# State-space token generation, two attention layers and a routed expert layer

A Trainium2 kernel in raw Bass, and a series of changes to it. Each change is traced through the code, then its result is given.

VectorE and GpSimd build complex powers for a diagonal state-space generator, TensorE multiplies them into `bank5` and `bank6`, and ScalarE copies the tokens to `xs_sb`, from which they are stored to `x_seq` and loaded back into `rows`. Two attention layers follow, the first causal with rotary turning and head norms, the second not; queries and keys are split into bfloat16 parts, transposed, and scored in rounds over the batch. The tokens are then routed, scattered into `x_sorted` by expert, and run through the expert matmuls in 24 slot tiles. Each engine has its own instruction stream, and named semaphores with hand-counted thresholds order every hand-over. The buffers of the `tok` phase and the `att` phase are taken from the same SBUF space one after the other, so waits also keep a later phase off bytes that an earlier one still uses.

## The inputs

The reference program's inputs, by name, type and shape:

~~~text
x: float32 [8, 256, 64, 2]
cls_tok: float32 [1, 1, 256]
L0_tok_log_dt: float32 [256]
L0_tok_inv_A_real: float32 [256, 64]
L0_tok_A_imag: float32 [256, 64]
L0_tok_B_ri: float32 [256, 64, 2]
L0_attn_W_kqv: float32 [768, 256]
L0_attn_W_proj: float32 [256, 256]
L0_attn_q_norm_w: float32 [16]
L0_attn_k_norm_w: float32 [16]
L0_ffn_ln1_g: float32 [256]
L0_ffn_ln1_b: float32 [256]
L0_ffn_ln2_g: float32 [256]
L0_ffn_ln2_b: float32 [256]
L0_ffn_wq: float32 [256, 256]
L0_ffn_bq: float32 [256]
L0_ffn_wk: float32 [256, 256]
L0_ffn_bk: float32 [256]
L0_ffn_wv: float32 [256, 256]
L0_ffn_bv: float32 [256]
L0_ffn_wo: float32 [256, 256]
L0_ffn_bo: float32 [256]
L0_ffn_gate_w: float32 [256, 8]
L0_ffn_gate_b: float32 [8]
L0_ffn_w1: float32 [8, 256, 1024]
L0_ffn_b1: float32 [8, 1024]
L0_ffn_w2: float32 [8, 1024, 256]
L0_ffn_b2: float32 [8, 256]
~~~

## The kernel

This version passes the check below. Parts that the changes do not touch are left out, as marked.

~~~python
from contextlib import ExitStack
import numpy as np
import concourse.bass as bass
from concourse import mybir
F32 = mybir.dt.float32
BF16 = mybir.dt.bfloat16
I32 = mybir.dt.int32
U32 = mybir.dt.uint32
ALU = mybir.AluOpType
ACT = mybir.ActivationFunctionType
AX = mybir.AxisListType.X
P = 128
B = 8
SEQ = 256
T = SEQ + 1
C = 256
HEADS = 16
D = C // HEADS
NS = 64
KC = C // P
TILES = 2 + B * SEQ // P
PARTS = 6
KS = PARTS * D
GROUPS = HEADS // 4
E = 8
F = 1024
FC = F // P
SLOT_TILES = 24
SLOTS = SLOT_TILES * P
ROW = 2 * C + 1
NEG = -1.0e30
NO_ROW = 1 << 20
AB, AA = 64, 4
CH = 4
EXP_MIN, EXP_MAX = -87.3, 88.7
ROUND = 1.5 * 2.0 ** 23
LN2_HIGH = 355.0 / 512
LN2_LOW = float(np.log(2)) - LN2_HIGH
HC = 32
def constants():
    p = np.arange(P)
    cols = {}
    cols["ident"] = np.eye(P)
    cols["before"] = (p[:, None] < p[None, :]) * 1.0
    cols["ones"] = np.ones((P, P))
    inv_freq = (1.0 / 10000.0 ** (np.arange(0, D, 2, dtype=np.float32) / np.float32(D))).astype(np.float32)
    pos = np.stack([np.zeros(P), 1 + p, 1 + P + p], 1).astype(np.float32)
    ang = (pos[:, :, None] * inv_freq).astype(np.float32)
    cos, sin = np.cos(ang), np.sin(ang)
    cols["cos"] = np.concatenate([cos, cos], -1).reshape(P, -1)
    cols["sin"] = np.concatenate([-sin, sin], -1).reshape(P, -1)
    h = np.arange(HEADS)
    own = np.zeros((P, HEADS, D))
    own[:HEADS] = (h[:, None] == h[None, :])[:, :, None]
    cols["own"] = own.reshape(P, -1)
    valid = np.ones((P, TILES))
    valid[B:, 0] = 0
    valid[:, 1] = 0
    cols["valid"] = valid
    cols["prefer"] = np.tile(E - np.arange(E), (P, TILES))
    cols["full"] = np.tile(P * np.arange(TILES - 1), (P, E))
    cols["tile_no"] = np.tile(np.repeat(np.arange(SLOT_TILES), E), (P, 1))
    restart = np.ones((P, E, TILES))
    restart[:, :, 0] = 0
    cols["restart"] = restart.reshape(P, -1)
    at, off = {}, 0
    for k, v in cols.items():
        at[k] = (off, v.shape[1])
        off += v.shape[1]
    table = np.concatenate(list(cols.values()), 1).astype(np.float32)
    halfs = {}
    halfs["identb"] = np.eye(P)
    halfs["mask_q"] = np.where(p[None, :] > p[:, None], NEG, 0.0)
    halfs["mask_k"] = np.where(p[:, None] > p[None, :], NEG, 0.0)
    selc = np.zeros((P, HEADS))
    for part in range(3):
        selc[32 * part + h, h] = 1
    halfs["selc"] = selc
    halfs["sel"] = np.repeat(selc[:, :, None], P, 2).reshape(P, -1)
    atb, off = {}, 0
    for k, v in halfs.items():
        atb[k] = (off, v.shape[1])
        off += v.shape[1]
    tableb = np.concatenate(list(halfs.values()), 1).astype(np.float32)
    out_row = np.full((P, TILES), NO_ROW)
    out_row[:B, 0] = np.arange(B) * T
    for b in range(B):
        for j in range(2):
            out_row[:, 2 + 2 * b + j] = b * T + 1 + j * P + p
    return table, at, tableb, atb, out_row.astype(np.int32)
def after(eng, semaphore, value):
    if not (isinstance(value, int) and value <= 0):
        eng.wait_ge(semaphore, value)
def col(x, n=1):
    return slice(x, x + n) if isinstance(x, int) else bass.ds(x, n)
# ... lines 96 to 106 left out
def bass_vit_tower(nc, A, out, at, atb, n_table, n_tableb):
    ctx = ExitStack()
    with ctx:
        def sb(name, shape, dt=F32, where=None):
            return (where or ctx).enter_context(nc.sbuf_tensor(name, shape, dt))
        def sem(name):
            return ctx.enter_context(nc.semaphore(name))
        psT = ctx.enter_context(nc.psum_tensor("psT", [P, 4, 512], F32))
        bank4 = ctx.enter_context(nc.psum_tensor("bank4", [P, 512], F32))
        bank5 = ctx.enter_context(nc.psum_tensor("bank5", [P, 512], F32))
        bank6 = ctx.enter_context(nc.psum_tensor("bank6", [P, 512], F32))
        bank7 = ctx.enter_context(nc.psum_tensor("bank7", [P, 512], F32))
        x_seq = nc.dram_tensor("x_seq", [B, SEQ, C], F32, kind="Internal").ap()
        v_cls = [nc.dram_tensor(f"v_cls{n}", [B, C], F32, kind="Internal").ap() for n in range(2)]
        x_sorted = nc.dram_tensor("x_sorted", [SLOTS, ROW], F32, kind="Internal").ap()
# ... lines 122 to 132 left out
        def tab(name, parts=P):
            o, n = at[name]
            return table[0:parts, o:o + n]
        ident = tab("ident")
        tok = ExitStack()
        zin = sb("zin", [P, 5, P], F32, tok)
        cin = sb("cin", [P, 2, B, P], F32, tok)
        zp = sb("zp", [P, 2, 8, P], F32, tok)
        zn = sb("zn", [P, 6, P], F32, tok)
        hre = [sb(f"hre{n}", [P, HC, AB], F32, tok) for n in range(2)]
        him = [sb(f"him{n}", [P, HC, AB], F32, tok) for n in range(2)]
        gre = [sb(f"gre{n}", [P, HC, AA, B], F32, tok) for n in range(2)]
        gim = [sb(f"gim{n}", [P, HC, AA, B], F32, tok) for n in range(2)]
        t1 = sb("t1", [P, HC * 32], F32, tok)
        t2 = sb("t2", [P, HC * 32], F32, tok)
        t3 = [sb(f"t3{n}", [P, HC * 32], F32, tok) for n in range(2)]
        t4 = sb("t4", [P, HC * 32], F32, tok)
        xs_sb = sb("xs_sb", [P, 2, CH, 8, AB], F32, tok)
        zt = t1[:, :].rearrange("p (k r) -> p k r", k=8)
        pad = rows[:, 2, :]
        tok.close()
        att = ExitStack()
        tableb = sb("tableb", [P, n_tableb], BF16, att)
        def tabb(name, parts=P):
            o, n = atb[name]
            return tableb[0:parts, o:o + n]
        identb = tabb("identb")
        wqkv = sb("wqkv", [P, KC, 3 * C], F32, att)
        wout = sb("wout", [P, KC, C], F32, att)
        vecs = sb("vecs", [P, 3 * C + 2 * C], F32, att)
        QT = [sb(f"QT{n}", [KS, HEADS, T], BF16, att) for n in range(2)]
        KT = [sb(f"KT{n}", [KS, HEADS, T], BF16, att) for n in range(2)]
        QTc = sb("QTc", [KS, HEADS, B], BF16, att)
        KTc = sb("KTc", [KS, HEADS, B], BF16, att)
        QZ = sb("QZ", [KS, HEADS, 31], BF16, att)
        KZ = sb("KZ", [KS, HEADS, 31], BF16, att)
        VA = [sb(f"VA{n}", [P, 2, HEADS, 32], F32, att) for n in range(2)]
        VC = sb("VC", [HEADS, B, D], F32, att)
        VB = sb("VB", [P, HEADS, 32], F32, att)
        NM = sb("NM", [P, 2, HEADS], F32, att)
        NR = sb("NR", [P, 2, HEADS], F32, att)
        MS = sb("MS", [P, 2, 3, 32], BF16, att)
        NMC = sb("NMC", [HEADS, 1], F32, att)
        NRC = sb("NRC", [HEADS, 1], F32, att)
        MC = sb("MC", [HEADS, 1], BF16, att)
        M3 = [sb(f"M3{n}", [KS, T], BF16, att) for n in range(2)]
        EC = sb("EC", [P, T], F32, att)
# ... lines 180 to 199 left out
        NPT = 8
        PT = [sb(f"PT{n}", [P, 2, T], F32, att) for n in range(NPT)]
        OT = sb("OT", [P, GROUPS, T], F32, att)
        OTc = sb("OTc", [P, GROUPS, B], F32, att)
        RZ = sb("RZ", [P, HEADS], F32, att)
        ON = sb("ON", [P, 2, C], F32, att)
        ONT = sb("ONT", [P, 4, P], F32, att)
# ... lines 207 to 212 left out
        GP = 3
# ... lines 214 to 228 left out
        exr = sb("exr", [P, SLOT_TILES], F32, moe)
        ex = sb("ex", [P, SLOT_TILES], I32, moe)
        XB = 4
        xst = [rows[:, n, :] for n in range(XB)]
        yo = [rows[:, 4 + n // 2, (n % 2) * C:(n % 2 + 1) * C] for n in range(XB)]
        midT = [rows[:, 6 + 2 * n:8 + 2 * n, 0:512].rearrange(
            "p t (k q) -> p t k q", q=P) for n in range(2)]
        w1s = [rows[:, 10 + 4 * n:14 + 4 * n, 0:512] for n in range(2)]
        xT = [sb(f"xT{n}", [P, KC, P], F32, moe) for n in range(2)]
        in_tab = sem("in_tab"); in_z = sem("in_z"); in_cls = sem("in_cls")
        in_ln = sem("in_ln"); in_w1 = sem("in_w1"); in_w2 = sem("in_w2"); in_moe = sem("in_moe"); in_tabb = sem("in_tabb")
        filled = sem("filled"); pad_stored = sem("pad_stored")
        z_step = sem("z_step")
        h_one = sem("h_one")
        dve_step = sem("dve_step"); pool_step = sem("pool_step")
        x_ps = sem("x_ps"); x_sb = sem("x_sb"); x_stored = [sem(f"x_stored{n}") for n in range(2)]; x_loaded = sem("x_loaded")
        cleared = sem("cleared"); z_done = sem("z_done"); zi_done = sem("zi_done")
        layers = []
        for name, causal in (("a", True), ("b", False)):
            L = Layer(name, causal)
            L.in_w = sem(name + "_in_w"); L.in_vec = sem(name + "_in_vec"); L.stat = sem(name + "_stat")
            L.mv = sem(name + "_mv"); L.rstd = sem(name + "_rstd"); L.hn = sem(name + "_hn")
            L.hnT_ps = sem(name + "_hnT_ps"); L.hnT = sem(name + "_hnT"); L.kq_ps = sem(name + "_kq_ps")
            L.qk = sem(name + "_qk"); L.v_ps = sem(name + "_v_ps"); L.v = sem(name + "_v"); L.va = sem(name + "_va")
            L.parts = sem(name + "_parts"); L.rest = sem(name + "_rest")
            L.kt_ps = sem(name + "_kt_ps"); L.qt_ps = sem(name + "_qt_ps"); L.kt = sem(name + "_kt")
            L.qt = sem(name + "_qt"); L.cls = sem(name + "_cls"); L.col0 = sem(name + "_col0")
            L.sq_ps = sem(name + "_sq_ps")
            L.mx = sem(name + "_mx"); L.ms = sem(name + "_ms"); L.scq_ps = sem(name + "_scq_ps")
            L.mc = sem(name + "_mc"); L.m3_ps = sem(name + "_m3_ps"); L.m3 = sem(name + "_m3")
            L.sck_ps = sem(name + "_sck_ps"); L.ec = sem(name + "_ec"); L.vb = sem(name + "_vb")
            L.st_ps = sem(name + "_st_ps"); L.exp = sem(name + "_exp"); L.pv = sem(name + "_pv")
            L.ot_raw = sem(name + "_ot_raw"); L.to_ps = sem(name + "_to_ps"); L.on = sem(name + "_on")
# ... lines 262 to 264 left out
            if causal:
                L.rc = sem(name + "_rc"); L.turn = sem(name + "_turn"); L.root = sem(name + "_root")
            else:
                L.ck_ps = sem(name + "_ck_ps"); L.ck = sem(name + "_ck")
# ... lines 269 to 282 left out
        def settle(eng):
            eng.sem_inc(passed, 1)
# ... lines 285 to 293 left out
        def load_rows(eng, n):
            eng.wait_ge(x_stored[n], 16 * 4 * AA)
            eng.dma_start(rows[:, 2:TILES, C:2 * C].rearrange("p (c j) f -> p c j f", j=2)[:, :, n, :],
                          x_seq[:, n * P:(n + 1) * P, :].rearrange("c p f -> p c f")).then_inc(x_loaded, 16)
        block = ctx.enter_context(nc.Block())
        @block.sync
        def _(sp):
            sp.dma_start(zin[:, :, :], A["z_in"]).then_inc(in_z, 16)
            sp.dma_start(cin[:, :, :, :], A["c_in"]).then_inc(in_z, 16)
            sp.dma_start(table[:, :], A["table"]).then_inc(in_tab, 16)
            sp.wait_ge(filled, 3)
            for n in range(SLOT_TILES):
                sp.dma_start(x_sorted[n * P:(n + 1) * P, :], pad).then_inc(pad_stored, 16)
            sp.wait_ge(pad_stored, 16 * SLOT_TILES)
            sp.dma_start(rows_i[:, :, 2 * C:ROW], A["out_row"].unsqueeze(2), allow_slow_non_contiguous=True).then_inc(in_cls, 16)
            sp.dma_start(rows[0:B, 0, C:2 * C], A["cls"]).then_inc(in_cls, 16)
            sp.dma_start(lnv[:, :], A["lnv"]).then_inc(in_ln, 16)
            sp.dma_start(gate_in[:, :, :], A["gate_w"].rearrange("(k p) e -> p k e", p=P)).then_inc(in_ln, 16)
            for e in range(E):
                sp.dma_start(w1a[:, e, :], A["w1"][e, 0:P, :]).then_inc(in_w1, 16)
            sp.wait_ge(z_done, CH)
            sp.wait_ge(zi_done, CH)
            sp.dma_start(tableb[:, :], A["tableb"]).then_inc(in_tabb, 16)
            for n, L in enumerate(layers):
                if n:
                    sp.wait_ge(layers[0].h, B + 1)
                sp.dma_start(wqkv[:, :, :], A["wqkv"][n].rearrange("(k p) f -> p k f", p=P)).then_inc(L.in_w, 16)
                sp.dma_start(wout[:, :, :], A["wout"][n].rearrange("(k p) f -> p k f", p=P)).then_inc(L.in_w, 16)
                sp.dma_start(vecs[:, :], A["vecs"][n]).then_inc(L.in_vec, 16)
                if n == 0:
                    store_rows(sp, 0)
                    load_rows(sp, 0)
                sp.wait_ge(L.v, 1)
                sp.dma_start(v_cls[n].rearrange("b (h d) -> b h d", d=D), vt[0:B, 0, :].rearrange("p (h d) -> p h d", d=D)).then_inc(L.v_out, 16)
                sp.wait_ge(L.v_out, 16)
                sp.dma_start(VC[:, :, :], v_cls[n].rearrange("b (h d) -> h b d", d=D)).then_inc(L.vc, 16)
            L = layers[1]
            sp.wait_ge(L.h, B + 1)
            sp.wait_ge(L.otc, B)
            sp.dma_start(b1t[:, :, :], A["b1t"]).then_inc(in_moe, 16)
            sp.dma_start(b2r[:, :, :], A["b2r"]).then_inc(in_moe, 16)
            for e in range(E):
                sp.dma_start(w1b[:, e, :], A["w1"][e, P:C, :]).then_inc(in_w1, 16)
            for e in range(E):
                sp.dma_start(w2[:, e, :, :], A["w2"][e].rearrange("(k p) f -> p k f", p=P)).then_inc(in_w2, 16)
            sp.wait_ge(sorted_out, 16 * (TILES - 1))
            for n in range(XB):
                sp.dma_start(xst[n], x_sorted[n * P:(n + 1) * P, :]).then_inc(m_x[n], 16)
            with sp.Fori(1, SLOT_TILES // XB) as m:
                for n in range(XB):
                    sp.wait_ge(m_out[n], 16 * m)
                    sp.dma_start(xst[n], x_sorted[bass.ds((XB * m + n) * P, P), :]).then_inc(m_x[n], 16)
        def bank(n):
            return {4: bank4, 5: bank5, 6: bank6, 7: bank7}[n]
        def tile_x(c, j):
            return rows[:, col(2 * c + j), C:2 * C].rearrange("p o f -> p (o f)")
        def tile_n(c, j):
            return rows[:, col(2 * c + j), 0:C].rearrange("p o f -> p (o f)")
        def q_from(L, i):
            return 1 + i * P if L.causal else 0
        def score_ps(L, h, j):
            if L.causal:
                return bank(5 + h % 2)[:, j * (1 + P):j * (1 + P) + 1 + (j + 1) * P]
            return bank(5 + h % 2)[:, j * SEQ:(j + 1) * SEQ]
        def score_t_ps(L, h, i):
            if L.causal:
                return psT[:, h % 4, i * SEQ:i * SEQ + SEQ - i * P]
            return psT[:, 2 * (h % 2) + i, 0:T]
        def weights(L, h, i):
            if L.causal:
                return PT[h % NPT][:, :, :].rearrange("p i q -> p (i q)")[:, i * SEQ:i * SEQ + SEQ - i * P]
            return PT[h % NPT][:, i, 0:T]
# ... lines 366 to 373 left out
        def expert_of(eng, s):
            return eng.value_load(ex[0:1, col(s)], min_val=0, max_val=E - 1)
# ... lines 376 to 513 left out
        def pe_round(pe, L, k, buf, value=True, score=True, front=True, back=True):
            if value:
                pe.wait_ge(L.v, min(k + 2, B + 1) if isinstance(k, int) else k + 2)
                if not L.causal:
                    pe.wait_ge(L.ck, k)
# ... lines 519 to 570 left out
        def score_heads(h):
            return range(max(h - 4, 0) * 8 // 5 if h < 14 else HEADS, min(max(h - 3, 0) * 8 // 5, HEADS))
# ... lines 573 to 582 left out
        def pe_attention(pe, L):
            pe.wait_ge(L.in_w, 32)
            pe.wait_ge(in_tabb, 16)
            pe.wait_ge(cleared, 9)
# ... lines 587 to 649 left out
        def pe_expert_tile(pe, m, n):
            s = XB * m + n
            if not (isinstance(s, int) and s == SLOT_TILES - 1):
                pe_sorted_turn(pe, m + (n + 1) // XB, (n + 1) % XB)
            pe_hidden(pe, s, n)
            if not (isinstance(s, int) and s == 0):
                pe_result(pe, s - 1, (n - 1) % XB)
        def pe_experts(pe):
            pe.wait_ge(r_ex, 1)
            pe.wait_ge(r_slot, 1)
            pe.wait_ge(in_w1, 32 * E)
            pe.wait_ge(in_w2, 16 * E)
            pe_sorted_turn(pe, 0, 0)
            expert_tiles(pe, pe_expert_tile)
            pe_result(pe, SLOT_TILES - 1, XB - 1)
        def heads_of(y, kq):
            return y[:, :, kq * C:(kq + 1) * C].rearrange("p j (h d) -> p j h d", d=D)
        def act_tokens(act, L, c):
            act.wait_ge(L.hnT_ps, c + 1)
            act.activation(hnT[:, :, :].rearrange("p k q -> p (k q)"), bank7[:, :], ACT.Copy).then_inc(L.hnT, 1)
        def act_keys_queries(act, L, c, j):
            if L.causal:
                act.wait_ge(L.kq_ps, 2 * c + j + 1)
                if j == 0:
                    after(act, L.turn, 14 * c)
                act.activation(qk[:, j, :], bank7[:, :], ACT.Copy).then_inc(L.qk, 1)
        def act_v(act, L, c):
            if L.causal:
                act.wait_ge(L.v_ps, c + 1)
                after(act, L.va, c)
                if isinstance(c, int) and c == 1:
                    act.wait_ge(L.v_out, 16)
                act.activation(vt[:, :, :].rearrange("p j f -> p (j f)"), bank7[:, :], ACT.Copy).then_inc(L.v, 1)
        def act_square(act, L, c):
            if L.causal:
                act.wait_ge(L.turn, 14 * c + 3)
                act.activation(yb[:, :, :], ya[:, :, :], ACT.Square).then_inc(L.root, 1)
        def act_root(act, L, c):
            if L.causal:
                act.wait_ge(L.turn, 14 * c + 5)
                act.activation(root0[:, :], msq[:, :], ACT.Ln).then_inc(L.root, 1)
                act.wait_ge(L.root, 3 * c + 2)
                act.activation(root0[:, :], root0[:, :], ACT.Exp, scale=-0.5).then_inc(L.root, 1)
        def act_high(act, L, c, kq):
            if kq == 0:
                act.wait_ge(L.turn if L.causal else L.qk, 14 * c + 14 if L.causal else 2 * c + 2)
                after(act, L.kt_ps, 4 * c)
                after(act, L.qt_ps, 4 * c)
                if L.causal and isinstance(c, int) and c == 0:
                    act.wait_ge(x_loaded, 32)
            st = (KSt, QSt)[kq]
            act.activation(st[:, :, :, 0, :], heads_of(ya if L.causal else qk, kq), ACT.Copy).then_inc(L.parts, 1)
        def act_mid(act, L, c, kq):
            st = (KSt, QSt)[kq]
            act.wait_ge(L.rest, 8 * c + kq + 1)
            act.activation(st[:, :, :, 3 if kq == 0 else 1, :], heads_of(yb, kq), ACT.Copy).then_inc(L.parts, 1)
        def act_stacks(act, L, c, buf, steps=range(4)):
            for s in steps:
                j, h0 = s // 2, 8 * (s % 2)
                act.wait_ge(L.kt_ps, 4 * c + s + 1)
                if s == 0:
                    after(act, L.st_ps, HEADS * (c - 2))
                    if isinstance(c, int) and c == 2:
                        act.wait_ge(L.cls, 2)
                act.activation(KT[buf][:, h0:h0 + 8, 1 + j * P:1 + (j + 1) * P],
                               bank5[:, :].bitcast(BF16)[0:KS, :].rearrange("p (h q) -> p h q", q=P),
                               ACT.Copy).then_inc(L.kt, 1)
        def act_maxima(act, L, c, buf):
            act.wait_ge(L.m3_ps, c)
            after(act, L.st_ps, HEADS * (c - 2))
            act.activation(M3[buf][:, 1:T], bank6[:, :].bitcast(BF16)[0:KS, 0:SEQ], ACT.Copy).then_inc(L.m3, 1)
# ... lines 721 to 735 left out
        def act_onT(act, L, c):
            act.wait_ge(L.onT_ps, c)
            act.activation(ONT[:, :, :].rearrange("p k q -> p (k q)"), bank7[:, :], ACT.Copy).then_inc(L.onT, 1)
# ... lines 739 to 751 left out
        def act_round(act, L, k, buf, value=True, score=True, front=True, back=True):
            if value:
                act.wait_ge(L.sck_ps, k)
                after(act, L.pv, GROUPS * (k - 1))
                act.activation(EC[0:HEADS, :], bank7[0:HEADS, 0:T], ACT.Exp).then_inc(L.ec, 1)
            for h in range(HEADS):
                if value:
# ... lines 759 to 805 left out
        def tok_operands(q, kind, width, k):
            def pick(ap):
                return ap.rearrange("p (j q g) -> p j q g", j=4, q=4)[:, :, q, :]
            G, H = (gre[q % 2], gim[q % 2]), (hre[q % 2], him[q % 2])
# ... lines 810 to 817 left out
                def rows_of(t, lo):
                    return t[:, :, :, :].rearrange("p (j g) a c -> p j g (a c)", j=4)[:, :, :, lo:lo + w]
# ... lines 820 to 824 left out
                def rows_of(t, lo):
                    return t[:, :, :].rearrange("p (j g) b -> p j g b", j=4)[:, :, :, lo:lo + w]
# ... lines 827 to 829 left out
            return x, y, o, lambda t: t[:, 0:HC * w].rearrange("p (j g b) -> p j g b", j=4, g=8)
        def dve_norm_stats(dve, c, x, stat, mv, s_stat, s_mv):
            settle(dve)
            for j in range(2):
                dve.bn_stats(stat[:, j, :], x(j)).then_inc(s_stat, 1)
            dve.wait_ge(s_stat, 2 * c + 2)
            settle(dve)
            for j in range(2):
                dve.bn_aggr(mv[:, j, :], stat[:, j, :]).then_inc(s_mv, 1)
        def dve_norm_out(dve, c, x, o, mv, rstd, s_rstd, s_out):
            dve.wait_ge(s_rstd, 2 * c + 2)
            for j in range(2):
                dve.tensor_scalar(o(j), x(j), mv[:, j, 0:1], rstd[:, j, :], ALU.subtract, ALU.mult).then_inc(s_out, 1)
        def dve_stats(dve, L, c):
            if L.causal:
# ... lines 845 to 853 left out
        def dve_norm(dve, L, c):
            after(dve, L.hnT_ps, c)
            x = tile_x if L.causal else tile_n
            dve_norm_out(dve, c, lambda j: x(c, j), lambda j: hn[:, j, :], mv, rstd, L.rstd, L.hn)
# ... lines 858 to 871 left out
        def rope_table(name, c, d0, d1):
            first = 0 if isinstance(c, int) and c == 0 else 1
            t = tab(name).rearrange("p (k d) -> p k d", d=D)[:, first:first + 2, d0:d1]
            return over(t, 2, 2 * HEADS)
        def by_head(t):
            return t[:, :, :].rearrange("p j (h d) -> p j h d", d=D)
        def dve_turn(dve, L, c):
            if L.causal:
                dve.wait_ge(L.qk, 2 * c + 2)
                after(dve, L.rest, 8 * c)
                q, o, E2 = by_head(qk), by_head(yb), D // 2
                dve.tensor_tensor(o[:, :, :, 0:E2], q[:, :, :, E2:D], rope_table("sin", c, 0, E2), ALU.mult).then_inc(L.turn, 1)
                dve.tensor_tensor(o[:, :, :, E2:D], q[:, :, :, 0:E2], rope_table("sin", c, E2, D), ALU.mult).then_inc(L.turn, 1)
        def dve_squares(dve, L, c):
            if L.causal:
                dve.wait_ge(L.root, 3 * c + 1)
                dve.tensor_reduce(ss[:, :], yb[:, :, :].rearrange("p j (h d) -> p (j h) d", d=D), AX, ALU.add).then_inc(L.turn, 1)
                dve.wait_ge(L.turn, 14 * c + 4)
                dve.tensor_scalar(msq[:, :], ss[:, :], 1.0 / D, 1e-18, ALU.mult, ALU.max).then_inc(L.turn, 1)
        def dve_scale(dve, L, c):
            if L.causal:
                k = 14 * c
                dve.wait_ge(L.root, 3 * c + 3)
                dve.tensor_tensor(tmp[:, :], root0[:, :], root0[:, :], ALU.mult).then_inc(L.turn, 1)
                dve.wait_ge(L.turn, k + 6)
                dve.tensor_tensor(tmp[:, :], tmp[:, :], msq[:, :], ALU.mult).then_inc(L.turn, 1)
                dve.wait_ge(L.turn, k + 7)
                dve.tensor_scalar(tmp[:, :], tmp[:, :], -0.5, 1.5, ALU.mult, ALU.add).then_inc(L.turn, 1)
                dve.wait_ge(L.turn, k + 8)
                dve.tensor_tensor(tmp[:, :], tmp[:, :], root0[:, :], ALU.mult).then_inc(L.turn, 1)
                dve.wait_ge(L.turn, k + 9)
                dve.scalar_tensor_tensor(tmp[:, :], ss[:, :], 1.0 / D, tmp[:, :], ALU.mult, ALU.mult).then_inc(L.turn, 1)
                dve.wait_ge(L.turn, k + 10)
                dve.tensor_scalar(tmp[:, :], tmp[:, :], 1e-6, None, ALU.add).then_inc(L.turn, 1)
                dve.wait_ge(L.turn, k + 11)
                dve.reciprocal(ss[:, :], tmp[:, :]).then_inc(L.turn, 1)
                dve.wait_ge(L.turn, k + 12)
                dve.tensor_tensor(yb[:, :, :].rearrange("p j (h d) -> p (j h) d", d=D),
                                  ya[:, :, :].rearrange("p j (h d) -> p (j h) d", d=D),
                                  over(ss[:, :], 2, D), ALU.mult).then_inc(L.turn, 1)
        def dve_rest(dve, L, c, kq):
            y, st = ya if L.causal else qk, (KSt, QSt)[kq]
            dve.wait_ge(L.parts, 4 * c + kq + 1)
            if L.causal:
                dve.wait_ge(L.turn, 14 * c + 14)
            dve.tensor_tensor(heads_of(yb, kq), heads_of(y, kq), st[:, :, :, 0, :], ALU.subtract).then_inc(L.rest, 1)
        def dve_low(dve, L, c):
            k = 8 * c
            for kq, st in ((0, KSt), (1, QSt)):
                dve.wait_ge(L.parts, 4 * c + 2 + kq + 1)
                dve.wait_ge(L.rest, k + kq + 1)
                dve.tensor_tensor(st[:, :, :, 5 if kq == 0 else 2, :], heads_of(yb, kq),
                                  st[:, :, :, 3 if kq == 0 else 1, :], ALU.subtract).then_inc(L.rest, 1)
            dve.tensor_copy(KSt[:, :, :, 1:3, :].rearrange("p j h a d -> p (j h) a d"),
                            over(KSt[:, :, :, 0, :].rearrange("p j h d -> p (j h) d"), 2, 2)).then_inc(L.rest, 1)
# ... lines 927 to 939 left out
        def dve_max(dve, L, c, h):
            dve.wait_ge(L.sq_ps, 32 * (c - 1) + 2 * h + 2)
            if L.causal:
                for j in range(2):
                    dve.tensor_reduce(NM[:, j, h:h + 1], score_ps(L, h, j), AX, ALU.max, negate=True).then_inc(L.mx, 1)
            else:
                dve.tensor_reduce(NM[:, :, h:h + 1], bank(5 + h % 2)[:, :].rearrange("p (j q) -> p j q", j=2),
                                  AX, ALU.max, negate=True).then_inc(L.mx, 2)
        def dve_maxima(dve, L, c):
            dve.wait_ge(L.mx, 32 * c)
            after(dve, L.m3_ps, c - 1)
            if not L.causal:
                dve.wait_ge(L.ck_ps, c)
                dve.scalar_tensor_tensor(NM[:, :, :], bank7[:, 0:2 * HEADS].rearrange("p (j h) -> p j h", j=2), -1.0,
                                         NM[:, :, :], ALU.mult, ALU.min).then_inc(L.ck, 1)
                dve.wait_ge(L.ck, c)
            ms = [MS[:, :, k, 0:HEADS] for k in range(3)]
            dve.tensor_copy(ms[0], NM[:, :, :]).then_inc(L.ms, 1)
            dve.wait_ge(L.ms, 4 * (c - 1) + 1)
            dve.tensor_tensor(NR[:, :, :], NM[:, :, :], ms[0], ALU.subtract).then_inc(L.ms, 1)
            dve.wait_ge(L.ms, 4 * (c - 1) + 2)
            dve.tensor_copy(ms[1], NR[:, :, :]).then_inc(L.ms, 1)
            dve.wait_ge(L.ms, 4 * (c - 1) + 3)
            dve.tensor_tensor(ms[2], NR[:, :, :], ms[1], ALU.subtract).then_inc(L.ms, 1)
        def dve_class_maxima(dve, L, c, buf):
            n = 1 if L.causal else T
            dve.wait_ge(L.scq_ps, c)
            after(dve, L.st_ps, HEADS * (c - 2))
            k = 6 * (c - 1)
            dve.tensor_reduce(NMC[:, :], bank5[0:HEADS, 0:n], AX, ALU.max, negate=True).then_inc(L.mc, 1)
            dve.wait_ge(L.mc, k + 1)
            dve.tensor_copy(M3[buf][0:HEADS, 0:1], NMC[:, :]).then_inc(L.mc, 1)
            dve.wait_ge(L.mc, k + 2)
            dve.tensor_tensor(NRC[:, :], NMC[:, :], M3[buf][0:HEADS, 0:1], ALU.subtract).then_inc(L.mc, 1)
            dve.wait_ge(L.mc, k + 3)
            dve.tensor_copy(MC[:, :], NRC[:, :]).then_inc(L.mc, 1)
            dve.wait_ge(L.mc, k + 4)
            dve.tensor_copy(M3[buf][32:32 + HEADS, 0:1], MC[:, :]).then_inc(L.mc, 1)
            dve.tensor_tensor(M3[buf][64:64 + HEADS, 0:1], NRC[:, :], MC[:, :], ALU.subtract).then_inc(L.mc, 1)
        def dve_out(dve, L, c, j, parts=P):
            n = 4 * (c - 1) + 2 * j
# ... lines 981 to 1049 left out
                    dve_second_out(dve, L, k - 2)
                if score and h == 13:
                    dve_maxima(dve, L, k + 1)
                if score and h == 14:
                    dve_class_maxima(dve, L, k + 1, 1 - buf)
                if front and h in (L.s_high + 1, L.s_high + 2):
                    dve_rest(dve, L, k + 2, h - L.s_high - 1)
                if front and h == 15:
                    dve_low(dve, L, k + 2)
        def dve_attention(dve, L):
            dve.wait_ge(L.in_vec, 16)
            if not L.causal:
                dve.wait_ge(L.in_w, 32)
                dve.tensor_scalar(wqkv[:, :, C:2 * C], wqkv[:, :, C:2 * C], D ** -0.5, None, ALU.mult).then_inc(cleared, 1)
            dve.tensor_scalar(vecs[:, C:2 * C], vecs[:, C:2 * C], D ** -0.5, None, ALU.mult).then_inc(cleared, 1)
            dve.wait_ge(cleared, 13 if L.causal else 15)
            for c in range(2):
                if c == 1 and L.causal:
                    dve.wait_ge(x_loaded, 32)
                dve_front(dve, L, c)
            rounds(dve, L, dve_round)
            dve_out(dve, L, B + 1, 0, parts=B)
            dve.wait_ge(L.pj_ps, B + 1)
            o = C if L.causal else 0
            dve.tensor_tensor(rows[0:B, 0, o:o + C], rows[0:B, 0, o:o + C], bank7[0:B, 0:C], ALU.add).then_inc(L.h, 1)
            dve.wait_ge(L.h, B + 1)
            dve_second(dve, L, B)
            dve_second_out(dve, L, B)
        def dve_routing(dve):
# ... lines 1079 to 1116 left out
            step(dve.tensor_reduce(exr[:, :], exf[:, :, :], AX, ALU.add))
            dve.tensor_scalar(ex[:, :], exr[:, :], float(E - 1), None, ALU.min).then_inc(r_ex, 1)
            dve.wait_ge(r_ex, 1)
        def dve_result(dve, s, n):
# ... lines 1121 to 1126 left out
        def dve_expert_tile(dve, m, n):
# ... lines 1128 to 1130 left out
            for k in range(FC):
                if k % 4 == 0:
                    dve.wait_ge(m_midT_ps, 2 * s + k // 4 + 1)
                dve.tensor_scalar(midT[n % 2][:, k // 4, k % 4, :], psT[:, 2 * (n % 2) + k // 4, (k % 4) * P:(k % 4 + 1) * P],
                                  b1t[:, bass.ds(e, 1), k], 0.0, ALU.add, ALU.max).then_inc(m_midT, 1)
            if not (isinstance(s, int) and s == 0):
                dve_result(dve, s - 1, (n - 1) % XB)
# ... lines 1138 to 1141 left out
        def root(pool, c, ve, mv, half, rstd, s_mv, s_rstd, eps):
            pool.wait_ge(s_mv, 2 * c + 2)
            settle(pool)
            pool.tensor_scalar(ve[:, :, :], mv[:, :, 1:2], eps, None, ALU.add).then_inc(s_rstd, 1)
            pool.wait_ge(s_rstd, 2 * c + 1)
            pool.tensor_tensor(rstd[:, :, :], ve[:, :, :], half.unsqueeze(2), ALU.pow).then_inc(s_rstd, 1)
# ... lines 1148 to 1158 left out
        def pool_turn(pool, L, c):
            if L.causal:
                pool.wait_ge(L.qk, 2 * c + 2)
                after(pool, L.rest, 8 * c)
                after(pool, L.parts, 4 * c)
                pool.tensor_tensor(by_head(ya), by_head(qk), rope_table("cos", c, 0, D), ALU.mult).then_inc(L.rc, 1)
                pool.wait_ge(L.turn, 14 * c + 2)
                pool.wait_ge(L.rc, c + 1)
                settle(pool)
                pool.tensor_tensor(ya[:, :, :], ya[:, :, :], yb[:, :, :], ALU.add).then_inc(L.turn, 1)
                pool.wait_ge(L.turn, 14 * c + 13)
                settle(pool)
                pool.tensor_tensor(ya[:, :, :], yb[:, :, :], over(vecs[:, 0:2 * C], 1, 2), ALU.mult).then_inc(L.turn, 1)
        def pool_values(pool, L, c, buf):
            pool.wait_ge(L.v, c + 1)
# ... lines 1174 to 1226 left out
        def pool_attention(pool, L):
            pool.wait_ge(L.in_vec, 16)
            pool.wait_ge(cleared, 13 if L.causal else 15)
            pool.wait_ge(in_ln, 32)
# ... lines 1231 to 1246 left out
        def pool_scatter(pool):
# ... lines 1248 to 1251 left out
            for t in range(TILES):
                if t != 1:
                    n = B if t == 0 else P
                    pool.indirect_dma_start(out=x_sorted, out_offset=bass.IndirectOffsetOnAxis(ap=slot[0:n, t:t + 1], axis=0),
                                            in_=rows[0:n, t, :], in_offset=None).then_inc(sorted_out, 16)
            with pool.Fori(0, SLOT_TILES // XB) as m:
                for n in range(XB):
# ... lines 1259 to 1268 left out
        def _(pe):
            pe.wait_ge(in_tab, 16)
            for q in range(CH):
                pe.wait_ge(z_done, q + 1)
                pe.wait_ge(zi_done, q + 1)
                for n in range(2):
                    ps = bank5 if n == 0 else bank6
                    if q:
                        pe.wait_ge(x_sb, 2 * (q - 1) + n + 1)
                    v = ps[:, :].rearrange("p (g b) -> p g b", b=AB)
                    lo, hi = n * 64, n * 64 + 64
                    for g in range(8):
                        for part, (gg, hh) in enumerate(((gre, hre), (gim, him))):
                            for j in range(4):
                                r = 8 * j + g
                                mm = pe.matmul(v[32 * j:32 * j + 32, g, :],
                                               gg[q % 2][lo:hi, r, :, :].rearrange("p a c -> p (a c)"),
                                               hh[q % 2][lo:hi, r, :], start=(part == 0), stop=(part == 1),
                                               skip_group_check=True)
                    mm.then_inc(x_ps, 1)
            for L in layers:
                pe_attention(pe, L)
            pe_routing(pe)
            pe_experts(pe)
        @block.scalar
        def _(act):
            for q in range(CH):
                for n in range(2):
                    act.wait_ge(x_ps, 2 * q + n + 1)
                    act.activation(xs_sb[:, n, q, :, :].rearrange("p g b -> p (g b)"),
                                   (bank5 if n == 0 else bank6)[:, :], ACT.Copy).then_inc(x_sb, 1)
            store_rows(act, 1)
            load_rows(act, 1)
            for L in layers:
                act_attention(act, L)
            act.wait_ge(r_hb, TILES)
            with act.Fori(0, TILES // 2 // GP) as m:
                for n in range(GP):
                    act.activation(gn[n][:, :, :], rows[:, bass.ds(2 * (GP * m + n), 2), 0:C], ACT.Copy).then_inc(r_gn, 1)
                for n in range(GP):
                    act.wait_ge(r_gT_ps, GP * m + n + 1)
                    act.activation(gT[n][:, :, :].rearrange("p k q -> p (k q)"), bank(5 + n)[:, :], ACT.Copy).then_inc(r_gT, 1)
            act.wait_ge(r_ex, 1)
            act.wait_ge(in_w1, 32 * E)
            act.wait_ge(sorted_out, 16 * (TILES - 1))
            expert_tiles(act, act_expert_tile)
        @block.vector
        def _(dve):
            dve.memset(rows[:, 0:2, 0:2 * C], 0.0).then_inc(filled, 1)
            n_z = [0]
            def z(ins):
                ins.then_inc(z_step, 1)
                n_z[0] += 1
                dve.wait_ge(z_step, n_z[0])
            dve.wait_ge(in_z, 32)
            ex_r, ex_n, ex_p = zt[:, 0:2, :], zt[:, 2:4, :], zt[:, 4:6, :]
            ex_i = zt[:, 6:8, :].bitcast(I32)
            z(dve.tensor_scalar(ex_r, zin[:, 0:2, :], EXP_MIN, EXP_MAX, ALU.max, ALU.min))
            z(dve.tensor_scalar(ex_n, ex_r, 1 / float(np.log(2)), ROUND, ALU.mult, ALU.add))
            z(dve.tensor_scalar(ex_n, ex_n, ROUND, None, ALU.subtract))
            z(dve.scalar_tensor_tensor(ex_r, ex_n, -LN2_HIGH, ex_r, ALU.mult, ALU.add))
            dve.tensor_scalar(ex_i, ex_n, 127.0, None, ALU.add).then_inc(z_step, 1)
            n_z[0] += 1
            z(dve.scalar_tensor_tensor(ex_r, ex_n, -LN2_LOW, ex_r, ALU.mult, ALU.add))
            z(dve.tensor_scalar(ex_p, ex_r, 1 / 5040, None, ALU.mult))
            for n in (720, 120, 24, 6, 2, 1):
                z(dve.scalar_tensor_tensor(ex_p, ex_p, 1 / n, ex_r, ALU.add, ALU.mult))
            z(dve.tensor_scalar(ex_i, ex_i, 23, None, ALU.logical_shift_left))
            z(dve.scalar_tensor_tensor(ex_r, ex_p, 1.0, zt[:, 6:8, :], ALU.add, ALU.mult))
            dt, ea = zt[:, 0, :], zt[:, 1, :]
            ur, ui, den, num = (zt[:, k, :] for k in (2, 3, 4, 5))
            a, b = zt[:, 6, :], zt[:, 7, :]
            zr, zi = zp[:, 0, 0, :], zp[:, 1, 0, :]
            z(dve.scalar_tensor_tensor(ur, dt, -0.5, ea, ALU.mult, ALU.mult))
            z(dve.scalar_tensor_tensor(ui, dt, 0.5, zin[:, 2, :], ALU.mult, ALU.mult))
            z(dve.tensor_tensor(a, ur, ur, ALU.mult))
            z(dve.tensor_tensor(b, ui, ui, ALU.mult))
            z(dve.tensor_tensor(a, a, b, ALU.add))
            z(dve.tensor_scalar(num, a, -1.0, 1.0, ALU.mult, ALU.add))
            z(dve.tensor_scalar(den, ur, -1.0, 1.0, ALU.mult, ALU.add))
            z(dve.tensor_tensor(den, den, den, ALU.mult))
# ... lines 1350 to 1367 left out
            for q in range(CH):
                for kind, width, k in tok_steps():
# ... lines 1370 to 1376 left out
                    dve.tensor_tensor(u3, xr, yi, ALU.mult).then_inc(dve_step, 1)
                    dve.tensor_tensor(u1, xr, yr, ALU.mult).then_inc(z_step, 1)
                    if n > 1:
                        dve.wait_ge(pool_step, 2 * (n - 1))
                    dve.tensor_tensor(u2, xi, yi, ALU.mult).then_inc(z_step, 1)
                    n_z[0] += 2
                    dve.wait_ge(z_step, n_z[0])
                    if kind == "h" and width == 32:
                        dve.tensor_tensor(o_r, u1, u2, ALU.subtract).then_inc(z_done, 1)
                        dve.wait_ge(z_done, q + 1)
                    else:
# ... lines 1388 to 1410 left out
        def _(pool):
            pool.memset(pad[:, 0:2 * C], 0.0).then_inc(filled, 1)
            pool.memset(rows_i[:, 2, 2 * C:ROW], NO_ROW).then_inc(filled, 1)
            for n in range(2):
                pool.memset(him[n][:, :, 0:1], 0.0).then_inc(h_one, 1)
            pool.wait_ge(h_one, 4)
            n = 0
            for q in range(CH):
                for kind, width, k in tok_steps():
                    n += 1
                    (xr, xi), (yr, yi), (o_r, o_i), shape = tok_operands(q, kind, width, k)
                    u3, u4 = shape(t3[n % 2]), shape(t4)
                    if n > 1:
                        pool.wait_ge(pool_step, 2 * (n - 1))
                    else:
                        pool.wait_ge(dve_step, 1)
                    if kind == "g0" and q >= 2:
                        pool.wait_ge(x_ps, 2 * (q - 1))
                    pool.tensor_tensor(u4, xi, yr, ALU.mult).then_inc(pool_step, 1)
                    pool.wait_ge(pool_step, 2 * n - 1)
                    pool.wait_ge(dve_step, n)
                    pool.tensor_tensor(o_i, u3, u4, ALU.add).then_inc(pool_step, 1)
                pool.wait_ge(pool_step, 2 * n)
                pool.sem_inc(zi_done, 1)
            for L in layers:
                pool_attention(pool, L)
            pool_scatter(pool)
def kernel(**inputs):
# ... lines 1439 to 1442 left out
    def by_state(x):
        return x.reshape(2, P, NS).transpose(0, 2, 1).reshape(P, P)
    def rep(x):
        return np.broadcast_to(x.reshape(1, -1), (P, x.size))
# ... lines 1447 to 1450 left out
    ker = dict(
# ... lines 1452 to 1457 left out
        vecs=np.stack([
            np.concatenate([rep(np.tile(a["L0_attn_k_norm_w"], HEADS)), rep(np.tile(a["L0_attn_q_norm_w"], HEADS)),
# ... lines 1460 to 1468 left out
    for k, v in ker.items():
        arrays["in_" + k] = np.ascontiguousarray(v)
        args[k] = nc.dram_tensor("in_" + k, v.shape, mybir.dt.from_np(v.dtype), kind="ExternalInput").ap()
    out = nc.dram_tensor("out", (B, T, C), F32, kind="ExternalOutput").ap()
# ... lines 1473 to 1476 left out
~~~

## The check

Each version is built for the chip and then run in the instruction-level simulator with its race detector on. The run must end, and the outputs must be finite and agree with the reference within bounds. A version can fail by a data race (a PSUM bank conflict among them), a semaphore race, a deadlock, NaN or inf, wrong values, a read of memory that it has not written, or a refusal by the build. The simulator fills memory that was never written with NaN and refuses most reads of bytes that still belong to an earlier tile.

## Change 1, to the kernel above

~~~diff
--- before.py
+++ after.py
@@ -1059,7 +1059,7 @@
         def dve_attention(dve, L):
             dve.wait_ge(L.in_vec, 16)
             if not L.causal:
-                dve.wait_ge(L.in_w, 32)
+                dve.wait_ge(L.in_w, 16)
                 dve.tensor_scalar(wqkv[:, :, C:2 * C], wqkv[:, :, C:2 * C], D ** -0.5, None, ALU.mult).then_inc(cleared, 1)
             dve.tensor_scalar(vecs[:, C:2 * C], vecs[:, C:2 * C], D ** -0.5, None, ALU.mult).then_inc(cleared, 1)
             dve.wait_ge(cleared, 13 if L.causal else 15)
~~~

The change lowers the wait on `L.in_w` from 32 to 16 before `dve_attention` scales the middle columns of `wqkv` in the second layer. Two things are to be checked: whether `L.in_w` at 16 means that the whole `wqkv` load has landed, given that the `wout` load adds to it too, and whether any earlier wait, such as that on `L.in_vec`, orders that load before the scaling.

For the second layer `sp` waits on `layers[0].h` and issues three loads in a row: `wqkv` and `wout`, each adding 16 to `L.in_w`, then `vecs`, adding 16 to `L.in_vec`. Each has a slowest dimension of 128 on both sides, so by the Trainium skill's DMA page each runs on all 16 engines, and each engine adds 1. Eight engines that have finished both of the first two loads also make 16. `L.in_w` at 16 therefore does not by itself mean that `wqkv` has landed.

`dve_attention` begins with `dve.wait_ge(L.in_vec, 16)`, and only the `vecs` load increments that semaphore, so all 16 engines must have posted their increment. The same page says that an engine consumes a ring in order and that its increment is a strongly ordered write, which lands only after every earlier write from that engine. `wqkv` stands before `vecs` on the same queue and engines, so all of it has landed when that wait passes.

The scaling touches no byte of `wout`, and `pe_attention` still waits for 32. The scaling reads complete data.

Verdict: it passes the check.

Result: the version passed the check.

## Change 2, to the kernel above

~~~diff
--- before.py
+++ after.py
@@ -238,7 +238,7 @@
         in_tab = sem("in_tab"); in_z = sem("in_z"); in_cls = sem("in_cls")
         in_ln = sem("in_ln"); in_w1 = sem("in_w1"); in_w2 = sem("in_w2"); in_moe = sem("in_moe"); in_tabb = sem("in_tabb")
         filled = sem("filled"); pad_stored = sem("pad_stored")
-        z_step = sem("z_step")
+        exp_in = sem("exp_in"); z_step = sem("z_step")
         h_one = sem("h_one")
         dve_step = sem("dve_step"); pool_step = sem("pool_step")
         x_ps = sem("x_ps"); x_sb = sem("x_sb"); x_stored = [sem(f"x_stored{n}") for n in range(2)]; x_loaded = sem("x_loaded")
@@ -695,8 +695,6 @@
                 act.wait_ge(L.turn if L.causal else L.qk, 14 * c + 14 if L.causal else 2 * c + 2)
                 after(act, L.kt_ps, 4 * c)
                 after(act, L.qt_ps, 4 * c)
-                if L.causal and isinstance(c, int) and c == 0:
-                    act.wait_ge(x_loaded, 32)
             st = (KSt, QSt)[kq]
             act.activation(st[:, :, :, 0, :], heads_of(ya if L.causal else qk, kq), ACT.Copy).then_inc(L.parts, 1)
         def act_mid(act, L, c, kq):
@@ -1292,6 +1290,8 @@
             pe_experts(pe)
         @block.scalar
         def _(act):
+            act.wait_ge(in_z, 32)
+            act.activation(zt[:, 0:2, :], zin[:, 0:2, :], ACT.Exp).then_inc(exp_in, 1)
             for q in range(CH):
                 for n in range(2):
                     act.wait_ge(x_ps, 2 * q + n + 1)
~~~

The change adds a ScalarE `Exp` from `zin` into `zt[:, 0:2, :]` that increments `exp_in`, keeps the VectorE polynomial, and removes the `x_loaded` wait from `act_high`. Two things are to be checked: whether the `Exp` write is ordered against VectorE's accesses to `zt[:, 0:2, :]`, and whether the first writes of `KSt` and `QSt` cannot touch `xs_sb` bytes that a store still reads.

`zt` is a view of `t1`, and the new ScalarE `Exp` writes `zt[:, 0:2, :]` after `act.wait_ge(in_z, 32)`. VectorE also waits only for `in_z` at 32, and its first polynomial line clamps `zin[:, 0:2, :]` into `ex_r`, which is `zt[:, 0:2, :]` as well. Both engines are released by the same two loads and write the same 256 words per partition. `exp_in` is incremented by the `Exp`, but no printed line waits for it, and ScalarE waits for no `z_step` before it. The two writes of `t1` have no order. An `Exp` that lands after the clamp can also replace the argument in `ex_r` that the polynomial goes on to use.

In `act_high`, the first writes of `KSt` and `QSt` now wait only for `L.turn` at 14. ScalarE's own `load_rows(act, 1)` waits for `x_stored[1]`, not for `x_stored[0]`, on which `sp` waits in `load_rows(sp, 0)`. Whether bytes are shared there rests on declarations that are not printed, but ScalarE reaches `act_attention` only after its token copies. The unordered writes of `t1` come first, and they are a data race.

Verdict: it fails with a data race.

Result: the version failed with a data race.

~~~text
RaceCondition: Single-core race (core 0)
WRITE(t1) without proper synchronization with prior op WRITE(t1) which is DVE instruction #2, but this WRITE is only synchronized with DVE instructions through #0.
Prior Instruction I-9221 : DVE TensorScalarPtr wait:S[in_z]>=32 out=[dt.float32@t1_set:[[1024, 128], [1, 256]]] in=[dt.float32@zin_set:[[640, 128], [1, 256]], -87.3, 88.7] op0=AluOpType.max reverse0=False op1=AluOpType.min reverse1=False apply_transpose=False is_tensor_scalar_addr=False is_scalar_tensor_tensor=False is_tensor_tensor_scan=False negate_second_output=False  update:S[z_step]++1
Current Instruction I-7279 : ACT Activation wait:S[in_z]>=32 out=[dt.float32@t1_set:[[1024, 128], [1, 256]]] in=[dt.float32@zin_set:[[640, 128], [1, 256]], 0, 1, 0] func=ActivationFunctionType.Exp  update:S[exp_in]++1
~~~

## Change 3, to the kernel above

~~~diff
--- before.py
+++ after.py
@@ -671,7 +671,8 @@
             if L.causal:
                 act.wait_ge(L.kq_ps, 2 * c + j + 1)
                 if j == 0:
-                    after(act, L.turn, 14 * c)
+                    after(act, L.turn, 12 * c - 10)
+                    after(act, L.rc, c)
                 act.activation(qk[:, j, :], bank7[:, :], ACT.Copy).then_inc(L.qk, 1)
         def act_v(act, L, c):
             if L.causal:
@@ -682,7 +683,7 @@
                 act.activation(vt[:, :, :].rearrange("p j f -> p (j f)"), bank7[:, :], ACT.Copy).then_inc(L.v, 1)
         def act_square(act, L, c):
             if L.causal:
-                act.wait_ge(L.turn, 14 * c + 3)
+                act.wait_ge(L.turn, 12 * c + 3)
                 act.activation(yb[:, :, :], ya[:, :, :], ACT.Square).then_inc(L.root, 1)
         def act_root(act, L, c):
             if L.causal:
~~~

The change replaces the `L.turn` threshold in `act_keys_queries` by `12 * c - 10` plus a wait on `L.rc`, and that in `act_square` by `12 * c + 3`. Two things are to be checked: whether `L.turn` at `12 * c + 3` implies that `pool_turn` has finished round `c`'s sum in `ya`, and whether the new pair of waits implies that `dve_turn` has finished reading the previous round's `qk`.

One causal round adds 14 to `L.turn`: two sine products in `dve_turn` (1, 2), the sum in `pool_turn` (3), two in `dve_squares` (4, 5), eight in `dve_scale` (6 to 13), and the last product in `pool_turn` (14). In round 0 the threshold of 3 is the sum. In round 1 the sum is count 17, while `12 * c + 3` is 15, which the first sine product of that round already reaches. `pool_turn` may then still be writing its cosine product into `ya`; that instruction increments only `L.rc`, and ScalarE has waited for `L.rc` at 1, round 0's product. `Square` reads `ya` with nothing to order it behind that write, and it overwrites `yb` beside the second sine product.

In `act_keys_queries`, round 1 waits for `L.turn` at 2 and `L.rc` at 1. These are the two sine products and the cosine product of round 0, so its `qk` has been read. For round 2 the threshold is 14, short of counts 15 and 16, the sine products of round 1. The wait in `act_root` for round 1, at 19, covers them where it comes first in ScalarE's stream, an order that is not printed. The read of `ya` in round 1 races before that.

Verdict: it fails with a data race.

Result: the version failed with a data race.

~~~text
RaceCondition: Single-core race (core 0)
READ(ya) without proper synchronization with prior op WRITE(ya) which is Pool instruction #93, but this READ is only synchronized with Pool instructions through #92.
Prior Instruction I-13483 :  PL TensorTensor wait:S[a_parts]>=4 out=[dt.float32@ya_set:[[1024, 128], [1, 1024]]] in=[dt.float32@qk_set:[[1024, 128], [1, 1024]], dt.float32@table_set+400:[[1370, 128], [16, 2], [0, 32], [1, 16]]] op=AluOpType.mult  update:S[a_rc]++1
Current Instruction I-7356 : ACT Activation wait:S[a_turn]>=15 out=[dt.float32@yb_set:[[1024, 128], [1, 1024]]] in=[dt.float32@ya_set:[[1024, 128], [1, 1024]], 0, 1, 0] func=ActivationFunctionType.Square  update:S[a_root]++1
~~~
